# Exchange of the sum and difference units of the row-Winograd convolution, with the window, weight and chain work rescheduled around the norms

A Trainium2 kernel in raw Bass, reviewed for correctness before it was run.

## The reference

~~~python
import numpy as np
import jax
import jax.numpy as jnp
def _softmax(x, axis=-1):
    return jax.nn.softmax(x, axis=axis)
def _gelu(x):
    return jax.nn.gelu(x, approximate=True)
def _silu(x):
    return jax.nn.silu(x)
def _sigmoid(x):
    return jax.nn.sigmoid(x)
def _layernorm(x, axis=-1, eps=1e-5):
    m = jnp.mean(x, axis=axis, keepdims=True)
    v = jnp.var(x, axis=axis, keepdims=True)
    return (x - m) / jnp.sqrt(v + eps)
def _scatter_add(tgt, idx, src, axis=0):
    return tgt.at[idx].add(src)
def _segment_sum(src, seg, n):
    return jax.ops.segment_sum(src, seg, n)
kernel_name = 'mk_conv_preact_d2_conv_nchw128_fa776f'
def setup_inputs(seed: int = 0):
    np.random.seed(seed)
    _w = jnp.asarray
    def _rec_inputs():
        import jax
        import jax.numpy as jnp
        _gk = jax.random.key(seed)
        x = -0.0003929 + 0.9999 * jax.random.normal(jax.random.fold_in(_gk, 1), (8, 128, 128, 128), jnp.float32)
        return x
    x = _rec_inputs()
    def _L0_conv_setup():
        import jax, jax.numpy as jnp
        import numpy as np
        HEADS = 4
        DIM_HEAD = 32
        DIM = 128
        HIDDEN = HEADS * DIM_HEAD
        key = jax.random.key(seed)
        k1, k2, k3, k4 = jax.random.split(key, 4)
        B, C, H, W = (8, DIM, 128, 128)
        x = jax.random.normal(k1, (B, C, H, W), dtype=jnp.float32)
        w_qkv = jax.random.normal(k2, (3 * HIDDEN, DIM), dtype=jnp.float32) * (1.0 / np.sqrt(DIM))
        w_out = jax.random.normal(k3, (DIM, HIDDEN), dtype=jnp.float32) * (1.0 / np.sqrt(HIDDEN))
        b_out = jax.random.normal(k4, (DIM,), dtype=jnp.float32) * 0.01
        return {'x': x, 'w_qkv': w_qkv, 'w_out': w_out, 'b_out': b_out}
    _L0_conv_all = _L0_conv_setup()
    _L0_conv_in = {k: v for k, v in _L0_conv_all.items() if k in ('w_qkv', 'w_out', 'b_out', )}
    del _L0_conv_all
    def _L1_conv_setup():
        import jax, jax.numpy as jnp
        import numpy as np
        K = 3
        OUT = 128
        PAD = K // 2
        key = jax.random.key(seed)
        k1, k2 = jax.random.split(key)
        x = jax.random.normal(k1, (32, 128, 56, 56), dtype=jnp.float32)
        weight = jax.random.normal(k2, (K * K * OUT, 128), dtype=jnp.float32) * 0.05
        return {'x': x, 'weight': weight}
    _L1_conv_all = _L1_conv_setup()
    _L1_conv_in = {k: v for k, v in _L1_conv_all.items() if k in ('weight', )}
    del _L1_conv_all
    return {
        "x": x,
        "L0_conv_w_qkv": _L0_conv_in["w_qkv"],
        "L0_conv_w_out": _L0_conv_in["w_out"],
        "L0_conv_b_out": _L0_conv_in["b_out"],
        "L1_conv_weight": _L1_conv_in["weight"],
    }
def reference(x, L0_conv_w_qkv, L0_conv_w_out, L0_conv_b_out, L1_conv_weight):
    import jax
    import jax.numpy as jnp
    def _L0_conv_ref(x, w_qkv, w_out, b_out):
        import jax, jax.numpy as jnp
        import numpy as np
        HEADS = 4
        DIM_HEAD = 32
        DIM = 128
        HIDDEN = HEADS * DIM_HEAD
        b, c, h, w = x.shape
        n = h * w
        qkv = jnp.einsum('bchw,oc->bohw', x, w_qkv)
        qkv = qkv.reshape(b, 3, HEADS, DIM_HEAD, n)
        q, k, v = (qkv[:, 0], qkv[:, 1], qkv[:, 2])
        k = jax.nn.softmax(k, axis=-1)
        context = jnp.einsum('bhdn,bhen->bhde', k, v)
        out = jnp.einsum('bhde,bhdn->bhen', context, q)
        out = out.reshape(b, HIDDEN, h, w)
        y = jnp.einsum('bchw,oc->bohw', out, w_out) + b_out[None, :, None, None]
        return y
    def _L1_conv_ref(x, weight):
        import jax, jax.numpy as jnp
        import numpy as np
        K = 3
        OUT = 128
        PAD = K // 2
        in_ch = x.shape[1]
        w = weight.reshape(K, K, OUT, in_ch).transpose(2, 3, 0, 1)
        return jax.lax.conv_general_dilated(x, w, window_strides=(1, 1), padding=((PAD, PAD), (PAD, PAD)), dimension_numbers=('NCHW', 'OIHW', 'NCHW'))
    def _gn(v, G=32, eps=1e-5):
        B_, C_, H_, W_ = v.shape
        g = v.reshape(B_, G, C_ // G, H_, W_)
        m = jnp.mean(g, axis=(2, 3, 4), keepdims=True)
        s = jnp.var(g, axis=(2, 3, 4), keepdims=True)
        return ((g - m) / jnp.sqrt(s + eps)).reshape(v.shape)
    def _ln_c(v, eps=1e-6):
        m = jnp.mean(v, axis=1, keepdims=True)
        s = jnp.var(v, axis=1, keepdims=True)
        return (v - m) / jnp.sqrt(s + eps)
    def _ln_t(v, eps=1e-5):
        m = jnp.mean(v, axis=-1, keepdims=True)
        s = jnp.var(v, axis=-1, keepdims=True)
        return (v - m) / jnp.sqrt(s + eps)
    def _to_tokens(v):
        B_, C_, H_, W_ = v.shape
        return v.reshape(B_, C_, H_ * W_).transpose(0, 2, 1)
    def _from_tokens(t, like):
        B_, C_, H_, W_ = like.shape
        return t.transpose(0, 2, 1).reshape(B_, C_, H_, W_)
    x = x + _L0_conv_ref(_gn(x), L0_conv_w_qkv, L0_conv_w_out, L0_conv_b_out)
    x = x + _L1_conv_ref(_gn(x), L1_conv_weight)
    return x
_drawn_inputs = setup_inputs
def setup_inputs(seed=0):
    import zlib
    import numpy as np
    out = dict(_drawn_inputs(seed))
    spreads = {}
    factors = {'L0_conv_b_out': 6.295}
    for name, (base, spread) in spreads.items():
        noise = np.random.default_rng([zlib.crc32(name.encode()), seed]).standard_normal(out[name].shape)
        drawn = base * np.exp(spread * noise) if base else spread * noise
        out[name] = jnp.asarray(drawn.astype(out[name].dtype))
    for name, factor in factors.items():
        out[name] = (out[name] * factor).astype(out[name].dtype)
    return out
~~~

## The kernel before

This version passed the check below.

Parts that the change does not touch are left out, as marked.

~~~python
from contextlib import ExitStack
import numpy as np
import concourse.bass as bass
import concourse.mybir as mybir
IMAGES, CH, HEIGHT, WIDTH = 8, 128, 128, 128
PIXELS = HEIGHT * WIDTH
GROUPS = 32
HEADS = 4
TAPS = 9
KSIZE = 3
EPS = 1e-5
CHUNK = 512
ROWS = CHUNK // WIDTH
TILES = PIXELS // CHUNK
SUB = CHUNK // 128
LOADS = 8
PER_LOAD = TILES // LOADS
STORES = TILES // 2
MACROS = TILES // 4
CT = 2 * CHUNK
CTILES = PIXELS // CT
PAIRS = CT // (2 * WIDTH)
UNITS = 4
M1, M2, M0, M3 = range(UNITS)
PADDED = WIDTH + 2
COLUMNS = (0, 2, 1)
ONES = 1
GRAM = ONES + CH
HUGE = 3.0e38
W_PIECES = [(M1, 0, 1), (M1, 1, 2), (M1, 2, 3), (M2, 0, 2), (M2, 2, 3), (M0, 0, 3), (M3, 0, 3)]
NEXT_UNIT_AT = 3
CHAIN = 4
ATTEND = range(2, 5)
PER_SLOT = 3
FIRST_PROJECTION = 20
PROJECTED = (3, 3, 3, 3, 3, 3, 3, 3, 3, 3, 2)
EARLY = (0, 3, 3, 2, 3, 3, 3, 3, 3, 3)
STATISTICS = (0, 2, 2, 2, 0)
# ... lines 39 to 61 left out
def build(nc, x, w_key, w_value, w_query, w_out, b_out, w_top, w_middle, w_bottom, identity, group_mean, head_mask, out):
    f32, f32r = mybir.dt.float32, mybir.dt.float32r
    ALU, ACT = mybir.AluOpType, mybir.ActivationFunctionType
    ctx = ExitStack()
    with ctx:
        def sb(name, shape, dt=f32):
            return ctx.enter_context(nc.sbuf_tensor(name, shape, dt))
        def ps(name, shape):
            return ctx.enter_context(nc.psum_tensor(name, shape, f32))
        def sem(name):
            return ctx.enter_context(nc.semaphore(name))
# ... lines 73 to 159 left out
        x1_ready = sem("x1_ready")
        rows_made = sem("rows_made")
        win_hi_ready = sem("win_hi_ready")
        win_lo_ready = sem("win_lo_ready")
        wc_mid_ready = sem("wc_mid_ready")
        wc_hi_ready = sem("wc_hi_ready")
        wc_lo_ready = sem("wc_lo_ready")
# ... lines 167 to 170 left out
        out_bias_ready = sem("out_bias_ready")
        weights_combined = sem("weights_combined")
        dve_settled = sem("dve_settled")
        DVE_STEPS = 7
        def x_chunk(j):
            return x_img[:, bass.ds(j * CHUNK, CHUNK)]
        def x1_chunk(j):
            return x1_img[:, bass.ds(j * CHUNK, CHUNK)]
        def rows(ap):
            return ap.rearrange("c (r w) -> c r w", w=WIDTH)
        def row_pairs(start, pairs=PAIRS):
            return x1_img[:, bass.ds(start, 2 * pairs * WIDTH)].rearrange("c (p two w) -> c two p w", two=2, w=WIDTH)
        def stage_rows(slot, which):
            return out_stage[:, slot, :].rearrange("c (p two w) -> c two p w", two=2, w=WIDTH)[:, which]
        def next_units(i, tile, last_round):
            t = 2 * i + tile // 2
            if tile % 2 == 0:
                return [(t, M0), (t, M3)]
            if last_round and tile == 3:
                return []
            return [(t + 1, M1), (t + 1, M2)]
        def places(work):
            if ("chain", 0) in work:
                return 2, (4, 5), 3
            if not work or work[0][0] == "stats":
                return 0, (0, 0), 0
            if ("first", 0) in work:
                return 0, (2, 3), 3
            if ("scale",) in work:
                return 0, (1, 1), 1
            if ("mean",) in work:
                return 0, (2, 2), 2
            return {2: (0, (0, 1), 1), 3: (0, (0, 1), 2), 6: (1, (1, 2), 4)}.get(len(work), (0, (0, 0), 0))
        def known(t, value):
            return isinstance(t, int) and t == value
        def blocks(ap):
            return ap.rearrange("n (s c) -> n s c", c=CH)
        def image_steps(engine, macro_step, transition):
            def step(q, conv, attend):
                def macro(i):
                    macro_step(i, q, conv, attend)
                if attend:
# ... lines 213 to 216 left out
                    for i in range(ATTEND.stop - 1, MACROS):
                        macro(i)
                else:
                    macro(0)
                    with engine.Fori(1, MACROS - 1) as i:
# ... lines 222 to 229 left out
        def work_of(i, tile, attend):
            if not attend:
                return []
            if not isinstance(i, int):
                first = (i - ATTEND.start) * (4 * PER_SLOT)
                return [("attend", first + k, k) for k in range(PER_SLOT * tile, PER_SLOT * (tile + 1))]
# ... lines 236 to 275 left out
        def _(pe):
# ... lines 277 to 280 left out
            def conv_part(p, i, tile, part, parts):
# ... lines 282 to 284 left out
                for unit, c in entries[len(entries) * part // parts:len(entries) * (part + 1) // parts]:
                    if c == 0:
# ... lines 287 to 291 left out
                        elif not known(t, 0):
                            pe.wait_ge(y_made, 2 * (CTILES * p + t - 1) + unit - M1 + 1)
                    if known(t, 0):
                        for n, (piece_unit, c0, _) in enumerate(W_PIECES):
# ... lines 296 to 322 left out
            def gram_product(q, j, slot):
# ... lines 324 to 329 left out
                last.then_inc(gram_done, 1)
            def chain(q, n):
                pe.wait_ge(chain_in, CHAIN * q + n + 1)
                if n == 0:
# ... lines 334 to 336 left out
                elif n == 2:
                    last = pe.matmul(mat_ps, chain_sb[:, :], wo_sb[:, :], start=True, stop=True)
                else:
                    last = pe.matmul(mat_ps, wq_sb[:, :], chain_sb[:, :], start=True, stop=True)
                last.then_inc(chain_out, 1)
# ... lines 342 to 348 left out
            def macro_step(i, q, conv, attend):
                for tile in range(4):
                    work = [w for w in work_of(i, tile, attend) if w[0] not in ("stats", "gather")]
                    norm = 0 if isinstance(i, int) and i < MACROS - 1 else 1
                    parts = max(1, len(work))
                    for part in range(parts):
                        w = work[part] if work else ("rest",)
                        if w[0] == "attend":
                            j, slot = w[1], w[2] % 2
                            if more(j, 1):
                                turn_x(q, j + 1, 1 - slot)
                            if more(j, 2):
                                key(q, j + 2, slot)
                            if more(j, 1):
                                turn_e(q, j + 1, 1 - slot)
                        elif w[0] == "chain":
                            chain(q, w[1])
                        elif w[0] == "project":
                            project(q, w[1])
                        elif w == ("first", 0):
                            pe.wait_ge(wk_ready, q + 1)
                            key(q, 0, 0)
                            turn_x(q, 0, 0)
                        elif w == ("first", 1):
                            key(q, 1, 1)
                        elif w == ("first", 2):
                            turn_e(q, 0, 0)
                        if conv:
                            conv_part(q - 1, i, tile, part, parts)
                        if w[0] == "attend":
                            gram_product(q, w[1], w[2] % 2)
                        elif w[0] == "mean":
                            pe.wait_ge(moments_ready, 2 * q + norm + 1)
                            pe.matmul(mean_ps, gmat[:, :], moments[:, norm, 0:1], start=True, stop=True).then_inc(mean_done, 1)
                        elif w[0] == "variance":
                            pe.wait_ge(var_in_ready, 2 * q + norm + 1)
                            pe.matmul(var_ps, gmat[:, :], var_in[:, norm:norm + 1], start=True, stop=True).then_inc(var_done, 1)
            pe.wait_ge(weights_loaded, 16 * 11)
            pe.wait_ge(constants_set, 4)
            image_steps(pe, macro_step, lambda q, conv, attend: None)
        @block.scalar
        def _(act):
            for dst, src in ((ident, identity), (gmat, group_mean), (mask, head_mask), (wk_raw, w_key), (wv_sb, w_value),
                             (wq_sb, w_query), (wo_sb, w_out), (b_sb, b_out), (wc_raw[:, M0, :], w_top), (wc_g1, w_middle),
                             (wc_raw[:, M3, :], w_bottom)):
                act.dma_start(dst[:, :], src).then_inc(weights_loaded, 16)
            for slot in range(2):
                act.sem_inc(stage_free[slot], 16)
            def exp_chunk(q, j, k):
                act.wait_ge(max_ready, TILES * q + j + 1)
                act.activation(e_chunk[:, k % 2, :], proj_ps[:, k % 2, :], ACT.Exp, bias=neg_max[:, k % 4:k % 4 + 1],
                               scale=-1.0).then_inc(exp_ready, 1)
                act.activation(alpha[:, k % 4:k % 4 + 1], neg_max[:, (k - 1) % 4:(k - 1) % 4 + 1], ACT.Exp,
                               bias=neg_max[:, k % 4:k % 4 + 1], scale=-1.0).then_inc(alpha_ready, 1)
            def key_hi(q, j, slot):
                act.wait_ge(xc_ready, TILES * q + j + 1)
                if not (isinstance(j, int) and j < 2):
                    act.wait_ge(key_done, TILES * q + j - 1)
                act.activation(xs_hi[:, slot, :], xc[:, slot, :], ACT.Identity).then_inc(key_hi_ready, 1)
# ... lines 408 to 413 left out
            def proj_in(q, j):
                if j >= 2:
                    act.wait_ge(proj_done, TILES * q + j - 1)
                else:
                    act.wait_ge(key_done, TILES * q + TILES - 1 + j)
                    act.wait_ge(xt_done, TILES * q + TILES - 1 + j)
                act.activation(xc[:, j % 2, :], x_chunk(j), ACT.Identity, bias=shift[:, 0:1]).then_inc(proj_in_ready, 1)
            def take_x1(q, conv, j):
                act.wait_ge(proj_done, TILES * q + j + 1)
                if conv:
                    act.wait_ge(rows_made, UNITS * (CTILES * (q - 1) + min((j + 1) // 2, CTILES - 1) + 1))
                act.activation(x1_chunk(j), proj_ps[:, j % 2, :], ACT.Identity, bias=x1_bias[:, 0:1]).then_inc(x1_ready, 1)
            def window_hi(p, t, unit, fresh=False):
                u = UNITS * (CTILES * p + t) + unit
                act.wait_ge(rows_made, u + 1)
                if not fresh:
                    act.wait_ge(unit_done, u - UNITS + 1)
                act.activation(win_hi[:, unit, :, 1:1 + WIDTH], t_rows[:, unit, :, :], ACT.Identity,
                               bias=x1_shift2[:, 0:1] if unit == M1 else 0.0).then_inc(win_hi_ready, 1)
            def take_m1(p, t):
                act.wait_ge(unit_done, UNITS * (CTILES * p + t) + M1 + 1)
                if not known(t, 0):
                    act.wait_ge(m2_taken, CTILES * p + t)
                act.activation(m1_sb[:, :], conv_ps[:, M1 % 2, :], ACT.Identity).then_inc(m1_taken, 1)
            def macro_step(i, q, conv, attend):
                last_round = isinstance(i, int) and i == MACROS - 1
                for tile in range(4):
                    work = work_of(i, tile, attend)
                    sums_at, windows_at, middle_at = places(work)
                    prepared = next_units(i, tile, last_round) if conv else []
                    for n, w in enumerate(work or [("rest",)]):
                        for (t, unit), at in zip(prepared, windows_at):
                            if n == at and not (known(t, 0) and unit == M0):
                                window_hi(q - 1, t, unit, fresh=known(t, 0))
                        if conv and n == middle_at and tile % 2 == 0:
                            take_m1(q - 1, 2 * i + tile // 2)
                        if w[0] == "attend":
# ... lines 451 to 459 left out
                        elif w[0] == "centre":
                            act.wait_ge(shift_ready, 2 * q + 1)
                            act.activation(xc[:, 0, :], x_chunk(0), ACT.Identity, bias=shift[:, 0:1]).then_inc(xc_ready, 1)
                            act.activation(xc[:, 1, :], x_chunk(1), ACT.Identity, bias=shift[:, 0:1]).then_inc(xc_ready, 1)
                        elif w[0] == "scale":
                            key_hi(q, 0, 0)
# ... lines 466 to 472 left out
                        elif w == ("first", 2):
                            take_et(q, 0, 0)
                        elif w == ("chain", 0):
                            proj_in(q, 0)
                            proj_in(q, 1)
                        elif w[0] == "project":
                            take_x1(q, conv, w[1])
                            if more(w[1], 2):
                                proj_in(q, w[1] + 2)
            def transition(q, conv, attend):
                if attend:
                    act.wait_ge(shift_ready, 2 * q + 2)
                    window_hi(q, 0, M1, fresh=not conv)
                    window_hi(q, 0, M2, fresh=not conv)
                    act.wait_ge(rstd_ready, 2 * q + 2)
                    for n, (unit, c0, c1) in enumerate(W_PIECES):
                        w = slice(c0 * CH, c1 * CH)
                        if n == len(W_PIECES) - 1:
                            window_hi(q, 0, M0, fresh=not conv)
                        if conv:
                            act.wait_ge(unit_done, UNITS * (CTILES * q - 1) + unit + 1)
                        if unit in (M1, M2) and c0 == KSIZE - 1:
                            act.wait_ge(wc_mid_ready, 2 * q + unit - M1 + 1)
                            act.activation(wc_hi[:, unit, w], wc_mid[:, unit, :], ACT.Identity).then_inc(wc_hi_ready, 1)
                        else:
                            act.activation(wc_hi[:, unit, w], wc_raw[:, unit, w], ACT.Identity,
                                           scale=rstd[:, 1:2]).then_inc(wc_hi_ready, 1)
            act.wait_ge(constants_set, 4)
            act.wait_ge(weights_loaded, 16 * 11)
            image_steps(act, macro_step, transition)
        @block.vector
        def _(dve):
# ... lines 505 to 509 left out
            def group_norm(q, norm, stage):
                n = 2 * q + norm + 1
                if stage == "gather":
                    if norm == 0:
                        dve.memset(neg_max[:, 3:4], HUGE).then_inc(start_set, 1)
                    else:
                        dve.memset(gram[:, :], 0.0).then_inc(gram_added, 1)
                    dve.bn_aggr(moments[:, norm, :], (x1_stats if norm else x_stats)[:, :]).then_inc(moments_ready, 1)
                elif stage == "mean":
                    dve.wait_ge(mean_done, n)
                    dve.wait_ge(moments_ready, n)
                    if norm == 0:
                        dve.tensor_scalar(shift[:, :], mean_ps, -1.0, None, ALU.mult).then_inc(shift_ready, 1)
                    else:
                        dve.tensor_scalar(x1_shift2[:, :], mean_ps, -2.0, None, ALU.mult)
                        dve.tensor_copy(x1_mean[:, :], mean_ps).then_inc(shift_ready, 1)
                    settle(q, dve.tensor_tensor(dev[:, norm:norm + 1], moments[:, norm, 0:1], mean_ps, ALU.subtract))
                    dve.scalar_tensor_tensor(out=var_in[:, norm:norm + 1], in0=dev[:, norm:norm + 1],
                                             scalar=dev[:, norm:norm + 1], in1=moments[:, norm, 1:2],
                                             op0=ALU.mult, op1=ALU.add).then_inc(var_in_ready, 1)
                else:
                    dve.wait_ge(var_done, n)
                    dve.tensor_scalar(var_eps[:, norm:norm + 1], var_ps, EPS, None, ALU.add).then_inc(var_eps_ready, 1)
            def x_statistics(q, j):
                if j % PER_LOAD == 0:
                    dve.wait_ge(x_loaded[j // PER_LOAD], 16 * (q + 1))
                return dve.bn_stats(x_stats[:, 6 * j:6 * j + 6], x_chunk(j))
            def centre(q, j, slot):
                if not (isinstance(j, int) and j < 2):
                    dve.wait_ge(xt_done, TILES * q + j - 1)
                dve.tensor_scalar(xc[:, slot, :], x_chunk(j), shift[:, 0:1], None, ALU.add).then_inc(xc_ready, 1)
            def running_max(q, j, k):
                dve.wait_ge(key_done, TILES * q + j + 1)
                if not (isinstance(j, int) and j == 0):
                    dve.wait_ge(max_ready, TILES * q + j)
                dve.tensor_scalar(e_chunk[:, k % 2, :], proj_ps[:, k % 2, :], 1.0, neg_max[:, (k - 1) % 4:(k - 1) % 4 + 1],
                                  ALU.mult, ALU.min, accum_out=neg_max[:, k % 4:k % 4 + 1]).then_inc(max_ready, 1)
            def key_lo(q, j, slot):
                dve.wait_ge(key_hi_ready, TILES * q + j + 1)
                dve.tensor_tensor(xs_lo[:, slot, :], xc[:, slot, :], xs_hi[:, slot, :].bitcast(f32),
                                  ALU.subtract).then_inc(key_lo_ready, 1)
            def add_gram(q, j, k):
                dve.wait_ge(gram_done, TILES * q + j + 1)
                dve.wait_ge(alpha_ready, TILES * q + j + 1)
                dve.wait_ge(gram_added, (TILES + 1) * q + j + 1)
                dve.scalar_tensor_tensor(out=gram[:, :], in0=gram[:, :], scalar=alpha[:, k % 4:k % 4 + 1],
                                         in1=gram_ps[:, 0:GRAM], op0=ALU.mult, op1=ALU.add).then_inc(gram_added, 1)
            def window_lo(p, t, unit):
                dve.wait_ge(win_hi_ready, UNITS * (CTILES * p + t) + unit + 1)
                hi = win_hi[:, unit, :, 1:1 + WIDTH].bitcast(f32)
                lo = win_lo[:, unit, :, 1:1 + WIDTH]
                if unit == M1:
                    dve.scalar_tensor_tensor(out=lo, in0=t_rows[:, unit, :, :], scalar=x1_shift2[:, 0:1], in1=hi,
                                             op0=ALU.add, op1=ALU.subtract).then_inc(win_lo_ready, 1)
                else:
                    dve.tensor_tensor(lo, t_rows[:, unit, :, :], hi, ALU.subtract).then_inc(win_lo_ready, 1)
            def take_m2(p, t, slot, i):
                dve.wait_ge(unit_done, UNITS * (CTILES * p + t) + M2 + 1)
                dve.wait_ge(m1_taken, CTILES * p + t + 1)
                dve.wait_ge(stage_free[slot], 16 * (MACROS * p + i + 1))
                dve.tensor_tensor(stage_rows(slot, 0), rows(m1_sb[:, :]), rows(conv_ps[:, M2 % 2, :]), ALU.add)
                dve.tensor_tensor(stage_rows(slot, 1), rows(m1_sb[:, :]), rows(conv_ps[:, M2 % 2, :]),
                                  ALU.subtract).then_inc(m2_taken, 1)
            def finish_rows(p, t, slot, which):
                unit = M3 if which else M0
                dve.wait_ge(unit_done, UNITS * (CTILES * p + t) + unit + 1)
                dve.wait_ge(m2_taken, CTILES * p + t + 1)
                dve.wait_ge(out_bias_ready, p + 1)
                dve.scalar_tensor_tensor(out=stage_rows(slot, which), in0=rows(conv_ps[:, unit % 2, :]),
                                         scalar=out_bias[:, 0:1], in1=stage_rows(slot, which), op0=ALU.add,
                                         op1=ALU.add).then_inc(y_made, 1)
            def prepare_weights():
                dve.wait_ge(weights_loaded, 16 * 11)
                ends = wc_raw[:, M1, :]
                dve.tensor_tensor(ends, wc_raw[:, M0, :], wc_raw[:, M3, :], ALU.add).then_inc(weights_combined, 1)
                dve.wait_ge(weights_combined, 1)
                dve.tensor_tensor(wc_raw[:, M2, :], ends, wc_g1[:, :], ALU.subtract).then_inc(weights_combined, 1)
                dve.tensor_tensor(ends, ends, wc_g1[:, :], ALU.add).then_inc(weights_combined, 1)
                dve.wait_ge(weights_combined, 3)
                dve.tensor_scalar(wc_raw[:, M1:M2 + 1, :], wc_raw[:, M1:M2 + 1, :], 0.5, None,
                                  ALU.mult).then_inc(weights_combined, 1)
                dve.tensor_scalar(half_ident[:, :], ident[:, :], 0.5, None, ALU.mult).then_inc(weights_combined, 1)
                dve.wait_ge(weights_combined, 5)
            def start_attention(q):
                dve.wait_ge(weights_loaded, 16 * 11)
                dve.tensor_tensor(x1_bias[:, :], b_sb[:, :], shift[:, 0:1], ALU.subtract)
                dve.wait_ge(rstd_ready, 2 * q + 1)
                settle(q, dve.tensor_scalar(wk_tmp[:, :], wk_raw[:, :], rstd[:, 0:1], -1.0, ALU.mult, ALU.mult))
                settle(q, dve.tensor_copy(wk_hi[:, :], wk_tmp[:, :]))
                dve.tensor_tensor(wk_lo[:, :], wk_tmp[:, :], wk_hi[:, :].bitcast(f32), ALU.subtract).then_inc(wk_ready, 1)
                key_lo(q, 0, 0)
                key_lo(q, 1, 1)
            def chain(q, n):
                if n == 0:
                    dve.wait_ge(gram_added, (TILES + 1) * (q + 1))
                    settle(q, dve.reciprocal(denom_inv[:, :], gram[:, 0:1]))
                    dve.tensor_scalar(gram[:, ONES:ONES + CH], gram[:, ONES:ONES + CH], denom_inv[:, 0:1], None,
                                      ALU.mult).then_inc(chain_in, 1)
                    dve.wait_ge(chain_out, CHAIN * q + 1)
                    dve.tensor_scalar(chain_sb[:, :], mat_ps, rstd[:, 0:1], None, ALU.mult).then_inc(chain_in, 1)
                elif n == 1:
                    dve.wait_ge(chain_out, CHAIN * q + 2)
                    dve.tensor_tensor(chain_sb[:, :], mat_ps, mask[:, :], ALU.mult).then_inc(chain_in, 1)
                elif n == 2:
                    dve.wait_ge(chain_out, CHAIN * q + 3)
                    dve.tensor_copy(chain_sb[:, :], mat_ps).then_inc(chain_in, 1)
                else:
                    dve.wait_ge(chain_out, CHAIN * q + 4)
                    dve.scalar_tensor_tensor(out=a_full[:, :], in0=mat_ps, scalar=rstd[:, 0:1], in1=ident[:, :],
                                             op0=ALU.mult, op1=ALU.add).then_inc(a_ready, 1)
            def macro_step(i, q, conv, attend):
                if known(i, 0):
                    steps[0] = 0
                last_round = known(i, MACROS - 1)
                norm = 1 if last_round else 0
                for tile in range(4):
                    work = work_of(i, tile, attend)
                    sums_at, windows_at, middle_at = places(work)
                    prepared = next_units(i, tile, last_round) if conv else []
                    t, slot = 2 * i + tile // 2, tile // 2
                    if known(q, 0) and known(i, 0) and tile == 0:
                        for j in range(sum(EARLY)):
                            x_statistics(q, j)
                    def convolution_part(n):
                        if conv and n == sums_at:
                            if tile % 2 == 1:
                                take_m2(q - 1, t, slot, i)
                            elif not known(t, 0):
                                finish_rows(q - 1, t - 1, 1 - slot, 1)
                        for (ahead, unit), at in zip(prepared, windows_at):
                            if n == at and not (known(ahead, 0) and unit == M0):
                                window_lo(q - 1, ahead, unit)
                        if conv and n == middle_at and tile % 2 == 1:
                            finish_rows(q - 1, t, slot, 0)
                    for n, w in enumerate(work or [("rest",)]):
                        if w[0] != "attend":
                            convolution_part(n)
                        if w[0] == "stats":
                            j = w[1]
                            ins = x_statistics(q, j)
                            if j == TILES - 1:
                                settle(q, ins)
                        elif w[0] in ("gather", "mean", "variance"):
                            group_norm(q, norm, w[0])
                        elif w[0] == "scale":
                            start_attention(q)
                        elif w == ("first", 0):
                            dve.wait_ge(start_set, q + 1)
                            running_max(q, 0, 0)
                            centre(q, 2, 0)
                        elif w == ("first", 1):
                            running_max(q, 1, 1)
                            key_lo(q, 2, 0)
# ... lines 663 to 666 left out
                            if more(j, 2):
                                running_max(q, j + 2, k + 2)
                            if more(j, 3):
                                key_lo(q, j + 3, (k + 3) % 2)
                            convolution_part(n)
                            add_gram(q, j, k)
                        elif w[0] == "chain":
                            if w[1] == 0 and not conv:
                                prepare_weights()
                            chain(q, w[1])
                        elif w[0] == "project":
                            j = w[1]
                            dve.wait_ge(x1_ready, TILES * q + j + 1)
                            ins = dve.bn_stats(x1_stats[:, 6 * j:6 * j + 6], x1_chunk(j))
                            if j == TILES - 1:
                                settle(q, ins)
                                group_norm(q, 1, "gather")
                    if attend and isinstance(i, int) and not known(q, IMAGES - 1):
                        for j in early_statistics(i, tile):
                            x_statistics(q + 1, j)
            def transition(q, conv, attend):
                if attend:
                    window_lo(q, 0, M1)
                    dve.wait_ge(rstd_ready, 2 * q + 2)
                    for n, (unit, c0, c1) in enumerate(W_PIECES):
                        w = slice(c0 * CH, c1 * CH)
                        if c1 == KSIZE and unit in (M1, M2):
                            dve.scalar_tensor_tensor(out=wc_mid[:, unit, :], in0=wc_raw[:, unit, w], scalar=rstd[:, 1:2],
                                                     in1=half_ident[:, :], op0=ALU.mult,
                                                     op1=ALU.add if unit == M1 else ALU.subtract).then_inc(wc_mid_ready, 1)
                        if conv and n == NEXT_UNIT_AT:
                            finish_rows(q - 1, CTILES - 1, 1, 1)
                        if n == NEXT_UNIT_AT:
                            window_lo(q, 0, M2)
                        if n == len(W_PIECES) - 1:
                            window_lo(q, 0, M0)
                        dve.wait_ge(wc_hi_ready, len(W_PIECES) * q + n + 1)
                        if c1 == KSIZE and unit in (M1, M2):
                            dve.wait_ge(wc_mid_ready, 2 * q + unit - M1 + 1)
                            dve.tensor_tensor(wc_lo[:, unit, w], wc_mid[:, unit, :], wc_hi[:, unit, w].bitcast(f32),
                                              ALU.subtract).then_inc(wc_lo_ready, 1)
                        else:
                            dve.scalar_tensor_tensor(out=wc_lo[:, unit, w], in0=wc_raw[:, unit, w], scalar=rstd[:, 1:2],
                                                     in1=wc_hi[:, unit, w].bitcast(f32), op0=ALU.mult,
                                                     op1=ALU.subtract).then_inc(wc_lo_ready, 1)
                    if conv:
                        dve.wait_ge(y_made, 2 * CTILES * q)
                    dve.tensor_copy(out_bias[:, :], x1_mean[:, :]).then_inc(out_bias_ready, 1)
                    assert steps[0] == DVE_STEPS, steps[0]
                elif conv:
                    finish_rows(q - 1, CTILES - 1, 1, 1)
            dve.wait_ge(constants_set, 4)
            dve.memset(gram[:, :], 0.0).then_inc(gram_added, 1)
            image_steps(dve, macro_step, transition)
        @block.gpsimd
        def _(pool):
            pool.memset(win_hi[:, :, :, :].bitcast(f32), 0.0).then_inc(constants_set, 1)
            pool.memset(win_lo[:, :, :, :].bitcast(f32), 0.0).then_inc(constants_set, 1)
            pool.memset(xt[:, :, :, 0:ONES], 1.0).then_inc(constants_set, 1)
            pool.memset(minus_half[:, :], -0.5).then_inc(constants_set, 1)
            pool.wait_ge(constants_set, 4)
            def rstd_of(q, norm):
                pool.wait_ge(var_eps_ready, 2 * q + norm + 1)
                pool.tensor_tensor(rstd[:, norm:norm + 1], var_eps[:, norm:norm + 1], minus_half[:, :],
                                   ALU.pow).then_inc(rstd_ready, 1)
            def make_rows(p, t, unit, fresh=False):
                if not fresh and unit in (M1, M0):
                    pool.wait_ge(win_lo_ready, UNITS * (CTILES * p + t - 1) + unit + 2)
                dst = t_rows[:, unit, :, :]
                here = row_pairs(t * CT)
                if unit == M1:
                    pool.tensor_tensor(dst, here[:, 0], here[:, 1], ALU.add).then_inc(rows_made, 1)
                elif unit == M2:
                    pool.tensor_tensor(dst, here[:, 1], here[:, 0], ALU.subtract).then_inc(rows_made, 1)
                elif unit == M0 and known(t, 0):
                    pool.tensor_scalar(dst[:, 0, :], here[:, 1, 0], -1.0, x1_mean[:, 0:1], ALU.mult, ALU.add)
                    pool.tensor_tensor(dst[:, 1:, :], row_pairs(WIDTH, PAIRS - 1)[:, 0], here[:, 1, 1:],
                                       ALU.subtract).then_inc(rows_made, 1)
                elif unit == M0:
                    pool.tensor_tensor(dst, row_pairs(t * CT - WIDTH)[:, 0], here[:, 1], ALU.subtract).then_inc(rows_made, 1)
                elif known(t, CTILES - 1):
                    pool.tensor_scalar(dst[:, PAIRS - 1, :], here[:, 0, PAIRS - 1], -1.0, x1_mean[:, 0:1], ALU.mult, ALU.add)
                    pool.tensor_tensor(dst[:, 0:PAIRS - 1, :], here[:, 0, 1:], here[:, 0, 0:PAIRS - 1],
                                       ALU.subtract).then_inc(rows_made, 1)
                else:
                    pool.tensor_tensor(dst, row_pairs(t * CT + 2 * WIDTH)[:, 0], here[:, 0],
                                       ALU.subtract).then_inc(rows_made, 1)
            def macro_step(i, q, conv, attend):
                for tile in range(4):
                    if conv:
                        for t, unit in next_units(i, tile, known(i, MACROS - 1)):
                            if not (known(t, 0) and unit == M0):
                                make_rows(q - 1, t, unit, fresh=known(t, 0))
                    for w in work_of(i, tile, attend):
                        if w[0] == "variance" and i < MACROS - 1:
                            rstd_of(q, 0)
            def transition(q, conv, attend):
                if attend:
                    pool.wait_ge(x1_ready, TILES * q + CT // CHUNK)
                    make_rows(q, 0, M1, fresh=not conv)
                    make_rows(q, 0, M2, fresh=not conv)
                    rstd_of(q, 1)
                    make_rows(q, 0, M0, fresh=True)
            image_steps(pool, macro_step, transition)
_ORDER = ["x", "w_key", "w_value", "w_query", "w_out", "b_out", "w_top", "w_middle", "w_bottom", "identity", "group_mean", "head_mask"]
def kernel(x, L0_conv_w_qkv, L0_conv_w_out, L0_conv_b_out, L1_conv_weight):
# ... lines 773 to 793 left out
    args = [nc.dram_tensor(f"in_{n}", arrays[n].shape, mybir.dt.float32, kind="ExternalInput").ap() for n in _ORDER]
    args.append(nc.dram_tensor("out", (IMAGES, CH, PIXELS), mybir.dt.float32, kind="ExternalOutput").ap())
# ... lines 796 to 799 left out
~~~

## The change

The unit that needs no mean shift, the difference of a row pair, becomes M1, so its window can be split before the second group norm's mean is known. The shifted sum becomes M2, and the signs of the weights, the residual identity and the output combination are exchanged to match. The first low window then runs ahead of the variance step, both centre-column weights are prepared early, and convolution work fills the waits in the attention chain. The aim is shorter stalls at the image boundary and in the chain slot.

~~~diff
--- before.py
+++ after.py
@@ -190,17 +190,17 @@
                 return []
             return [(t + 1, M1), (t + 1, M2)]
         def places(work):
             if ("chain", 0) in work:
-                return 2, (4, 5), 3
+                return None, (4, 5), 4
             if not work or work[0][0] == "stats":
                 return 0, (0, 0), 0
             if ("first", 0) in work:
                 return 0, (2, 3), 3
             if ("scale",) in work:
                 return 0, (1, 1), 1
             if ("mean",) in work:
-                return 0, (2, 2), 2
+                return 0, (1, 2), 2
             return {2: (0, (0, 1), 1), 3: (0, (0, 1), 2), 6: (1, (1, 2), 4)}.get(len(work), (0, (0, 0), 0))
         def known(t, value):
             return isinstance(t, int) and t == value
         def blocks(ap):
@@ -360,10 +360,8 @@
                             if more(j, 2):
                                 key(q, j + 2, slot)
                             if more(j, 1):
                                 turn_e(q, j + 1, 1 - slot)
-                        elif w[0] == "chain":
-                            chain(q, w[1])
                         elif w[0] == "project":
                             project(q, w[1])
                         elif w == ("first", 0):
                             pe.wait_ge(wk_ready, q + 1)
@@ -374,8 +372,10 @@
                         elif w == ("first", 2):
                             turn_e(q, 0, 0)
                         if conv:
                             conv_part(q - 1, i, tile, part, parts)
+                        if w[0] == "chain":
+                            chain(q, w[1])
                         if w[0] == "attend":
                             gram_product(q, w[1], w[2] % 2)
                         elif w[0] == "mean":
                             pe.wait_ge(moments_ready, 2 * q + norm + 1)
@@ -428,9 +428,9 @@
                 act.wait_ge(rows_made, u + 1)
                 if not fresh:
                     act.wait_ge(unit_done, u - UNITS + 1)
                 act.activation(win_hi[:, unit, :, 1:1 + WIDTH], t_rows[:, unit, :, :], ACT.Identity,
-                               bias=x1_shift2[:, 0:1] if unit == M1 else 0.0).then_inc(win_hi_ready, 1)
+                               bias=x1_shift2[:, 0:1] if unit == M2 else 0.0).then_inc(win_hi_ready, 1)
             def take_m1(p, t):
                 act.wait_ge(unit_done, UNITS * (CTILES * p + t) + M1 + 1)
                 if not known(t, 0):
                     act.wait_ge(m2_taken, CTILES * p + t)
@@ -480,10 +480,10 @@
                             if more(w[1], 2):
                                 proj_in(q, w[1] + 2)
             def transition(q, conv, attend):
                 if attend:
+                    window_hi(q, 0, M1, fresh=not conv)
                     act.wait_ge(shift_ready, 2 * q + 2)
-                    window_hi(q, 0, M1, fresh=not conv)
                     window_hi(q, 0, M2, fresh=not conv)
                     act.wait_ge(rstd_ready, 2 * q + 2)
                     for n, (unit, c0, c1) in enumerate(W_PIECES):
                         w = slice(c0 * CH, c1 * CH)
@@ -557,9 +557,9 @@
             def window_lo(p, t, unit):
                 dve.wait_ge(win_hi_ready, UNITS * (CTILES * p + t) + unit + 1)
                 hi = win_hi[:, unit, :, 1:1 + WIDTH].bitcast(f32)
                 lo = win_lo[:, unit, :, 1:1 + WIDTH]
-                if unit == M1:
+                if unit == M2:
                     dve.scalar_tensor_tensor(out=lo, in0=t_rows[:, unit, :, :], scalar=x1_shift2[:, 0:1], in1=hi,
                                              op0=ALU.add, op1=ALU.subtract).then_inc(win_lo_ready, 1)
                 else:
                     dve.tensor_tensor(lo, t_rows[:, unit, :, :], hi, ALU.subtract).then_inc(win_lo_ready, 1)
@@ -567,9 +567,9 @@
                 dve.wait_ge(unit_done, UNITS * (CTILES * p + t) + M2 + 1)
                 dve.wait_ge(m1_taken, CTILES * p + t + 1)
                 dve.wait_ge(stage_free[slot], 16 * (MACROS * p + i + 1))
                 dve.tensor_tensor(stage_rows(slot, 0), rows(m1_sb[:, :]), rows(conv_ps[:, M2 % 2, :]), ALU.add)
-                dve.tensor_tensor(stage_rows(slot, 1), rows(m1_sb[:, :]), rows(conv_ps[:, M2 % 2, :]),
+                dve.tensor_tensor(stage_rows(slot, 1), rows(conv_ps[:, M2 % 2, :]), rows(m1_sb[:, :]),
                                   ALU.subtract).then_inc(m2_taken, 1)
             def finish_rows(p, t, slot, which):
                 unit = M3 if which else M0
                 dve.wait_ge(unit_done, UNITS * (CTILES * p + t) + unit + 1)
@@ -582,10 +582,10 @@
                 dve.wait_ge(weights_loaded, 16 * 11)
                 ends = wc_raw[:, M1, :]
                 dve.tensor_tensor(ends, wc_raw[:, M0, :], wc_raw[:, M3, :], ALU.add).then_inc(weights_combined, 1)
                 dve.wait_ge(weights_combined, 1)
-                dve.tensor_tensor(wc_raw[:, M2, :], ends, wc_g1[:, :], ALU.subtract).then_inc(weights_combined, 1)
-                dve.tensor_tensor(ends, ends, wc_g1[:, :], ALU.add).then_inc(weights_combined, 1)
+                dve.tensor_tensor(wc_raw[:, M2, :], ends, wc_g1[:, :], ALU.add).then_inc(weights_combined, 1)
+                dve.tensor_tensor(ends, ends, wc_g1[:, :], ALU.subtract).then_inc(weights_combined, 1)
                 dve.wait_ge(weights_combined, 3)
                 dve.tensor_scalar(wc_raw[:, M1:M2 + 1, :], wc_raw[:, M1:M2 + 1, :], 0.5, None,
                                   ALU.mult).then_inc(weights_combined, 1)
                 dve.tensor_scalar(half_ident[:, :], ident[:, :], 0.5, None, ALU.mult).then_inc(weights_combined, 1)
@@ -598,14 +598,15 @@
                 settle(q, dve.tensor_copy(wk_hi[:, :], wk_tmp[:, :]))
                 dve.tensor_tensor(wk_lo[:, :], wk_tmp[:, :], wk_hi[:, :].bitcast(f32), ALU.subtract).then_inc(wk_ready, 1)
                 key_lo(q, 0, 0)
                 key_lo(q, 1, 1)
-            def chain(q, n):
+            def chain(q, n, beside):
                 if n == 0:
                     dve.wait_ge(gram_added, (TILES + 1) * (q + 1))
                     settle(q, dve.reciprocal(denom_inv[:, :], gram[:, 0:1]))
                     dve.tensor_scalar(gram[:, ONES:ONES + CH], gram[:, ONES:ONES + CH], denom_inv[:, 0:1], None,
                                       ALU.mult).then_inc(chain_in, 1)
+                    beside()
                     dve.wait_ge(chain_out, CHAIN * q + 1)
                     dve.tensor_scalar(chain_sb[:, :], mat_ps, rstd[:, 0:1], None, ALU.mult).then_inc(chain_in, 1)
                 elif n == 1:
                     dve.wait_ge(chain_out, CHAIN * q + 2)
@@ -629,14 +630,17 @@
                     t, slot = 2 * i + tile // 2, tile // 2
                     if known(q, 0) and known(i, 0) and tile == 0:
                         for j in range(sum(EARLY)):
                             x_statistics(q, j)
+                    def last_odd_rows():
+                        if conv and tile % 2 == 0 and not known(t, 0):
+                            finish_rows(q - 1, t - 1, 1 - slot, 1)
                     def convolution_part(n):
                         if conv and n == sums_at:
                             if tile % 2 == 1:
                                 take_m2(q - 1, t, slot, i)
-                            elif not known(t, 0):
-                                finish_rows(q - 1, t - 1, 1 - slot, 1)
+                            else:
+                                last_odd_rows()
                         for (ahead, unit), at in zip(prepared, windows_at):
                             if n == at and not (known(ahead, 0) and unit == M0):
                                 window_lo(q - 1, ahead, unit)
                         if conv and n == middle_at and tile % 2 == 1:
@@ -649,8 +653,10 @@
                             ins = x_statistics(q, j)
                             if j == TILES - 1:
                                 settle(q, ins)
                         elif w[0] in ("gather", "mean", "variance"):
+                            if last_round and w[0] == "variance":
+                                window_lo(q, 0, M1)
                             group_norm(q, norm, w[0])
                         elif w[0] == "scale":
                             start_attention(q)
                         elif w == ("first", 0):
@@ -672,9 +678,9 @@
                             add_gram(q, j, k)
                         elif w[0] == "chain":
                             if w[1] == 0 and not conv:
                                 prepare_weights()
-                            chain(q, w[1])
+                            chain(q, w[1], last_odd_rows)
                         elif w[0] == "project":
                             j = w[1]
                             dve.wait_ge(x1_ready, TILES * q + j + 1)
                             ins = dve.bn_stats(x1_stats[:, 6 * j:6 * j + 6], x1_chunk(j))
@@ -685,20 +691,23 @@
                         for j in early_statistics(i, tile):
                             x_statistics(q + 1, j)
             def transition(q, conv, attend):
                 if attend:
-                    window_lo(q, 0, M1)
                     dve.wait_ge(rstd_ready, 2 * q + 2)
                     for n, (unit, c0, c1) in enumerate(W_PIECES):
                         w = slice(c0 * CH, c1 * CH)
-                        if c1 == KSIZE and unit in (M1, M2):
-                            dve.scalar_tensor_tensor(out=wc_mid[:, unit, :], in0=wc_raw[:, unit, w], scalar=rstd[:, 1:2],
-                                                     in1=half_ident[:, :], op0=ALU.mult,
-                                                     op1=ALU.add if unit == M1 else ALU.subtract).then_inc(wc_mid_ready, 1)
+                        if n == 1:
+                            centre_column = slice((KSIZE - 1) * CH, KSIZE * CH)
+                            dve.scalar_tensor_tensor(out=wc_mid[:, M1, :], in0=wc_raw[:, M1, centre_column],
+                                                     scalar=rstd[:, 1:2], in1=half_ident[:, :], op0=ALU.mult,
+                                                     op1=ALU.subtract).then_inc(wc_mid_ready, 1)
+                            dve.scalar_tensor_tensor(out=wc_mid[:, M2, :], in0=wc_raw[:, M2, centre_column],
+                                                     scalar=rstd[:, 1:2], in1=half_ident[:, :], op0=ALU.mult,
+                                                     op1=ALU.add).then_inc(wc_mid_ready, 1)
+                        if n == NEXT_UNIT_AT:
+                            window_lo(q, 0, M2)
                         if conv and n == NEXT_UNIT_AT:
                             finish_rows(q - 1, CTILES - 1, 1, 1)
-                        if n == NEXT_UNIT_AT:
-                            window_lo(q, 0, M2)
                         if n == len(W_PIECES) - 1:
                             window_lo(q, 0, M0)
                         dve.wait_ge(wc_hi_ready, len(W_PIECES) * q + n + 1)
                         if c1 == KSIZE and unit in (M1, M2):
@@ -734,11 +743,11 @@
                     pool.wait_ge(win_lo_ready, UNITS * (CTILES * p + t - 1) + unit + 2)
                 dst = t_rows[:, unit, :, :]
                 here = row_pairs(t * CT)
                 if unit == M1:
+                    pool.tensor_tensor(dst, here[:, 1], here[:, 0], ALU.subtract).then_inc(rows_made, 1)
+                elif unit == M2:
                     pool.tensor_tensor(dst, here[:, 0], here[:, 1], ALU.add).then_inc(rows_made, 1)
-                elif unit == M2:
-                    pool.tensor_tensor(dst, here[:, 1], here[:, 0], ALU.subtract).then_inc(rows_made, 1)
                 elif unit == M0 and known(t, 0):
                     pool.tensor_scalar(dst[:, 0, :], here[:, 1, 0], -1.0, x1_mean[:, 0:1], ALU.mult, ALU.add)
                     pool.tensor_tensor(dst[:, 1:, :], row_pairs(WIDTH, PAIRS - 1)[:, 0], here[:, 1, 1:],
                                        ALU.subtract).then_inc(rows_made, 1)
~~~

## The check

The check is the build for the chip, then a run in the instruction-level simulator with its race detector on. The run must end, and the outputs must be finite and agree with the reference within bounds. The ways it can end:

A. it passes
B. a data race: two accesses to the same memory (SBUF, PSUM or DRAM) that nothing orders, a PSUM bank conflict among them
C. a semaphore race: a wait that different increments can meet, or an increment or clear that is not ordered with a wait and can change what the wait sees
D. deadlock or hang: instructions wait on each other for ever, whether the build finds the cycle, the simulator stops, or the run times out
E. NaN or inf turns up in an output or on the way
F. wrong values: finite, but they differ from the reference by more than the check allows
G. a read of memory that was never written or still holds another tile's data, or an access out of bounds
H. the build refuses the kernel: no space, an operand or instruction that the hardware rules do not allow, or a check of the builder such as low-precision accumulation
I. the chip stops the program with an error

## The review, before the run

**Algebra of the exchange.** Let d1, d2 be the even and odd rows of a pair.
- M1 now holds `here[:, 1] - here[:, 0]` = d2−d1, with weights `ends - wc_g1`, halved. M2 holds d1+d2, with `ends + wc_g1`, halved.
- `wc_raw[:, M2, :]` is computed before `ends` is overwritten in place, so both read the original sum.
- Row 0 is m1+m2. Row 1 is `conv_ps[M2] - m1_sb`, sum minus difference. Both are right, and only one operand is in PSUM.
- The residual needs +½ on the sum and −½ on the difference. `wc_mid` uses `subtract` for M1 and `add` for M2. This gives d1 and d2, less the mean that `out_bias` restores.
- The −2·mean shift moves to M2 in both `window_hi` and `window_lo`.

**`x1_shift2`.** For t=0 ACT still waits `shift_ready, 2 * q + 2` before M2. DVE's M2 read waits on the `win_hi_ready` that follows. The next image's overwrite comes after DVE's `window_lo(q-1, 15, M2)`, which waited for ACT's last read. Safe.

**`window_hi(q, 0, M1)` before `shift_ready`.** It waits `rows_made` 64q+1. Pool gives that only after `win_lo_ready` 64q−2, so DVE's old reads of `t_rows` and `win_hi` are over. It also waits `unit_done` 64q−3, which is PE's M1 at t=15. `win_lo[M1]` is covered by the same chain.

**`window_lo(q, 0, M1)` before variance.** It needs ACT in its transition, which follows `take_x1` of chunk 31. It also needs Pool's first `make_rows` there, which precedes `rstd_of(q, 1)`. PE's M1 at t=15 runs in tile 2. None of these waits for `var_eps_ready`, so there is no cycle. `win_lo_ready` keeps its order: (15,M3), (q,0,M1), (q,0,M2), (q,0,M0).

**`wc_mid` at n == 1.** ACT supplies pieces 0 and 1 without it, and DVE writes both halves before waiting for piece 1. The counts 2q+1 and 2q+2 still match, and DVE's own `wait_ge(wc_mid_ready, ...)` remains. `centre_column` is the former c0=2 slice. The previous image's readers were waited for through `wc_hi_ready`.

**Chain slot.**
- `sums_at` is None, so `finish_rows(t-1, M3)` comes only from `beside()`, and only on an even tile.
- Windows at positions 4 and 5 need at least six entries. Four chains beside three projections (slot 20) or beside two attends (slot 18) both fall on even tiles.
- PE now runs `conv_part` before `chain`. With 7 parts the six column entries fall in parts 1 to 6, so M2 starts at part 4; with 6 parts, at part 3.
- DVE's `beside()` follows the first `chain_in`, which needs only earlier `gram_done`. The `y_made` wait is therefore met.
- `take_m1` at 4 follows M1's last column, and position 4 is reached.

**Mean slot windows (1, 2).** Position 2 was already reached, so position 1 is too. The windows need only units from the preceding tile. `DVE_STEPS` stays 7, since no `settle` was added.

**Least trusted place.** At `NEXT_UNIT_AT`, `window_lo(q, 0, M2)` now precedes `finish_rows(q - 1, CTILES - 1, 1, 1)`.
- That `finish_rows` reads conv bank 1 (M3 % 2), which PE's M2 at t=0 will overwrite.
- The visible `y_made` wait is skipped there by `elif not known(t, 0)`. `win_lo_ready` 64q+2 no longer implies that the read is over.
- What remains is the per-piece wait in the omitted `W_PIECES` loop. If it is on `wc_lo_ready` 7q+4, DVE issues that increment after `finish_rows` and the order holds. If PE starts on `wc_hi_ready` alone, ACT can run ahead and the bank races.
- The loop stands ahead of the matmuls, and `wc_lo_ready` is the count that covers both halves, so the safe reading is much likelier.
- M1 into bank 0 is ordered the same way by piece 0, which follows all of slot 31.

Chances: A 0.79, B 0.08, C 0.01, D 0.06, E 0.01, F 0.03, G 0.01, H 0.01, I 0.00.

Forecast: A.

## The result

The version deadlocked.

~~~text
DeadlockException: Deadlock detected!
simulate(): machine quiescent with 14 timeline(s) still parked — deadlock:
  core 0 I-10111: parked on SemWait { wait: SyncWait { sync_type: semaphore, id: 149, ant_name: Some("y_made"), wait_mode: sem_ge_reg, wait_value: None, wait_reg: Some("SP_tmp_136") }, receive_overhead_ns: 0 }
  core 0 I-10323: parked on DeviceAcquire { device: Engine { engine: DVE, component: WAIT_STAGE }, role: OTHER, parts: DeviceParts { mask: 65535, mode: 0 } }
  core 0 I-2170: parked on DeviceAcquire { device: Engine { engine: PE, component: WAIT_STAGE }, role: OTHER, parts: DeviceParts { mask: 65535, mode: 0 } }
  core 0 I-2170: parked on SemWait { wait: SyncWait { sync_type: semaphore, id: 148, ant_name: Some("m2_taken"), wait_mode: sem_ge_reg, wait_value: None, wait_reg: Some("PE_tmp_2144") }, receive_overhead_ns: 29 }
  core 0 I-2171: parked on DeviceAcquire { device: Engine { engine: PE, component: WAIT_STAGE }, role: OTHER, parts: DeviceParts { mask: 65535, mode: 0 } }
  core 0 I-2172: parked on DeviceAcquire { device: Engine { engine: PE, component: WAIT_STAGE }, role: OTHER, parts: DeviceParts { mask: 65535, mode: 0 } }
  core 0 I-2174: parked on DeviceAcquire { device: Engine { engine: PE, component: WAIT_STAGE }, role: OTHER, parts: DeviceParts { mask: 65535, mode: 0 } }
  core 0 I-5356: parked on SemWait { wait: SyncWait { sync_type: semaphore, id: 138, ant_name: Some("proj_done"), wait_mode: sem_ge_reg, wait_value: None, wait_reg: Some("Activation_tmp_4822") }, receive_overhead_ns: 4 }
  core 0 I-8029: parked on SemWait { wait: SyncWait { sync_type: semaphore, id: 135, ant_name: Some("chain_out"), wait_mode: sem_ge_reg, wait_value: None, wait_reg: Some("DVE_tmp_8026") }, receive_overhead_ns: 7 }
  core 0 I-9693: parked on SemWait { wait: SyncWait { sync_type: semaphore, id: 142, ant_name: Some("win_lo_ready"), wait_mode: sem_ge_reg, wait_value: None, wait_reg: Some("Pool_tmp_9690") }, receive_overhead_ns: 35 }
  core 0 I-9694: parked on DeviceAcquire { device: Engine { engine: Pool, component: WAIT_STAGE }, role: OTHER, parts: DeviceParts { mask: 65535, mode: 0 } }
  core 0 I-9696: parked on DeviceAcquire { device: Engine { engine: Pool, component: WAIT_STAGE }, role: OTHER, parts: DeviceParts { mask: 65535, mode: 0 } }
  Core 0: DVE waits for PE, PE waits for DVE.
  The program has branches, so an instruction said to be still to come may never run.
[cut]
~~~

## The repair

A later version passed the same check. Against the failing version:

~~~diff
--- before.py
+++ after.py
@@ -625,27 +625,26 @@
                 norm = 1 if last_round else 0
                 for tile in range(4):
                     work = work_of(i, tile, attend)
                     sums_at, windows_at, middle_at = places(work)
                     prepared = next_units(i, tile, last_round) if conv else []
                     t, slot = 2 * i + tile // 2, tile // 2
                     if known(q, 0) and known(i, 0) and tile == 0:
                         for j in range(sum(EARLY)):
                             x_statistics(q, j)
-                    def last_odd_rows():
-                        if conv and tile % 2 == 0 and not known(t, 0):
+                    def sums():
+                        if conv and tile % 2 == 1:
+                            take_m2(q - 1, t, slot, i)
+                        elif conv and not known(t, 0):
                             finish_rows(q - 1, t - 1, 1 - slot, 1)
                     def convolution_part(n):
-                        if conv and n == sums_at:
-                            if tile % 2 == 1:
-                                take_m2(q - 1, t, slot, i)
-                            else:
-                                last_odd_rows()
+                        if n == sums_at:
+                            sums()
                         for (ahead, unit), at in zip(prepared, windows_at):
                             if n == at and not (known(ahead, 0) and unit == M0):
                                 window_lo(q - 1, ahead, unit)
                         if conv and n == middle_at and tile % 2 == 1:
                             finish_rows(q - 1, t, slot, 0)
                     for n, w in enumerate(work or [("rest",)]):
                         if w[0] != "attend":
                             convolution_part(n)
                         if w[0] == "stats":
@@ -673,19 +672,19 @@
                             if more(j, 2):
                                 running_max(q, j + 2, k + 2)
                             if more(j, 3):
                                 key_lo(q, j + 3, (k + 3) % 2)
                             convolution_part(n)
                             add_gram(q, j, k)
                         elif w[0] == "chain":
                             if w[1] == 0 and not conv:
                                 prepare_weights()
-                            chain(q, w[1], last_odd_rows)
+                            chain(q, w[1], sums)
                         elif w[0] == "project":
                             j = w[1]
                             dve.wait_ge(x1_ready, TILES * q + j + 1)
                             ins = dve.bn_stats(x1_stats[:, 6 * j:6 * j + 6], x1_chunk(j))
                             if j == TILES - 1:
                                 settle(q, ins)
                                 group_norm(q, 1, "gather")
                     if attend and isinstance(i, int) and not known(q, IMAGES - 1):
                         for j in early_statistics(i, tile):
~~~

## Why

**The fault.** In the slot that holds the attention chain, the change makes DVE leave out `take_m2`.

Before the change, `places` returned `2, (4, 5), 3` for that slot. `convolution_part(2)` then ran `take_m2` on an odd tile, or `finish_rows(q - 1, t - 1, 1 - slot, 1)` on an even one. Now `places` returns `None, (4, 5), 4`. No position equals `None`, so the branch under `n == sums_at` never runs there.

Its replacement is `beside()`, which is `last_odd_rows`. That function holds only the even case: `if conv and tile % 2 == 0 and not known(t, 0):`. On an odd tile it does nothing.

**Which parity the chain slot has.** The part of `work_of` that fills this slot is left out, so the repair decides. On an even tile, `sums` does exactly what `last_odd_rows` did. The two differ only by the `take_m2` branch for `tile % 2 == 1`. The repair passes, so the chain slot falls on an odd tile in a step with `conv`.

The constants agree. Three attends per tile from macro 2 put the last two of 32 in slot 18, if the packing goes on unchanged. `FIRST_PROJECTION = 20` leaves slot 19 between them, which is macro 4, tile 3.

**How it locks.** On an odd tile PE runs M0 and M3 of row tile t. M3 uses conv bank 1 (`unit % 2`), the bank M2 of the same t has filled. PE therefore needs `m2_taken` at 16p + t + 1 before M3. That line is left out, but the tool names the wait, and the M1 and M2 units wait on `y_made` instead. Only `take_m2` increments `m2_taken`, once per t.

- DVE, in code order: it issues a chain input, calls an empty `beside()`, and waits on `chain_out` at the chain steps. The next `take_m2` in its stream belongs to a later odd tile.
- PE, in code order: in each part it runs `conv_part` and then `chain`. Its M3 wait on `m2_taken` stands ahead of the chain step that would raise `chain_out`.

DVE holds the only source of `m2_taken` but stands at `chain_out`. PE holds the only source of `chain_out` but stands at `m2_taken`. That is "DVE waits for PE, PE waits for DVE." Past `chain_out`, DVE would still have met its own `dve.wait_ge(m2_taken, CTILES * p + t + 1)` in `finish_rows`, at `middle_at` = 4, with the increment missing.

The other parked engines are downstream. `y_made` (SP) and `win_lo_ready` (Pool) come from DVE, and `proj_done` (ACT) comes from PE. A step without `conv` loses nothing, because both `last_odd_rows` and `take_m2` depend on `conv`.

**The repair.** The curing lines are the new branch in `sums`, `if conv and tile % 2 == 1:` with `take_m2(q - 1, t, slot, i)`, and `chain(q, w[1], sums)`, which passes it as `beside`. `take_m2` now runs between the chain input and the `chain_out` wait. It needs M2's `unit_done` and ACT's `m1_taken`, both from the preceding even tile, and a free stage. None of these needs the pending chain product. This restores lost work rather than silencing the check. The rewritten body of `convolution_part`, `if n == sums_at:` with `sums()`, only moves code.

The repair leaves alone the exchange of M1 and M2, the weights, the window moves, the transition order and the order of `conv_part` and `chain` on PE. All of these passed with it.

**Not settled.** The output does not show which chain step DVE had reached, the numeric wait values, or the exact entries of the slot.

## On a chip

Yes: the missing increment leaves PE and DVE waiting on each other on a chip as well, and the execute would end in a timeout. This rests on the code and on the Trainium skill's "Debugging Trainium Hangs", which lists an unsatisfiable set of semaphore waits as a cause of hangs; it was not run on a chip.

## The review in hindsight

The step that went wrong is "Four chains beside three projections (slot 20) or beside two attends (slot 18) both fall on even tiles." The review assumed that one of two guessed layouts was right and closed the suspicion with it. The filling of that slot stands in left-out lines, so the parity was open.

The printed code argued for keeping it open. The old branch under `n == sums_at` had an odd case, while `last_odd_rows` tests `tile % 2 == 0` and has no else. With `sums_at` equal to None, an odd chain slot loses `take_m2` outright. The constants also leave an odd slot, 19, between the last attends and `FIRST_PROJECTION = 20`, and the review did not consider it.

Comparing the `m2_taken` increments for each parity with the visible wait in `finish_rows`, `CTILES * p + t + 1`, would have shown one short on an odd tile, before any run. The review had noticed that `beside()` acts "only on an even tile", which was half of the finding.

The place it trusted least, conv bank 1 at `NEXT_UNIT_AT`, did not fail: the repaired version keeps that order and passes.

## What to carry to other kernels

When a change moves work out of a shared dispatch point into a callback, list every branch the old point could take and check that the callback covers each one, for every parity or index at which it can be called. A sentinel such as `None` that switches the old point off drops every branch the callback lacks. Then recount the increments of each semaphore per trip: one skipped producer is enough to close a cycle between two in-order engines. Where the schedule that fixes the parity is not visible, treat both cases as live.
